# A change to a kernel

A Trainium2 kernel in Tile. Each change is traced through the code before it is run; then its result is given, and at the end why.

## The inputs

From the reference program:

~~~python
kernel_name = 'mk_conv_seq_d2_conv_nchw192_8c7def'
~~~

The reference program's inputs, by name, type and shape:

~~~text
x: float32 [16, 192, 56, 56]
L0_conv_norm1_g: float32 [192]
L0_conv_norm1_b: float32 [192]
L0_conv_qkv_w: float32 [192, 576]
L0_conv_qkv_b: float32 [576]
L0_conv_proj_w: float32 [192, 192]
L0_conv_proj_b: float32 [192]
L0_conv_rel_bias: float32 [169, 6]
L0_conv_norm2_g: float32 [192]
L0_conv_norm2_b: float32 [192]
L0_conv_fc1_w: float32 [192, 768]
L0_conv_fc1_b: float32 [768]
L0_conv_fc2_w: float32 [768, 192]
L0_conv_fc2_b: float32 [192]
L1_conv_w1: float32 [48, 192]
L1_conv_gamma: float32 [48]
L1_conv_beta: float32 [48]
L1_conv_running_mean: float32 [48]
L1_conv_running_var: float32 [48]
L1_conv_w2: float32 [1728, 48]
L1_conv_b2: float32 [1728]
L1_conv_bias: float32 [192]
~~~

## The kernel

This version passes the check below. Parts that the changes do not touch are left out, as marked.

~~~python
from contextlib import ExitStack
import concourse.bass as bass
import concourse.tile as tile
from concourse import mybir
from concourse.masks import make_identity
from concourse._compat import with_exitstack
F32 = mybir.dt.float32
AF = mybir.ActivationFunctionType
ALU = mybir.AluOpType
AX = mybir.AxisListType
DIM, HEADS, HD = 192, 6, 32
G = 3
IMG = 56
NTOK = IMG * IMG
WS, SHIFT = 7, 3
NWIN = IMG // WS
N = WS * WS
UT = NWIN * N
PW = 64 + N
NU = 4
LR = NU * WS
HID = 4 * DIM
NFC = HID // 128
RED = DIM // 4
NTAP = 4
SCALE = HD ** -0.5
EPS = 1e-5
MASKED = -3.0e38
HT = UT // 2
TL = 32
QL = 25
class Keys(tuple):
    pass
def flat(keys):
    return [x for k in keys for x in (k if isinstance(k, Keys) else (k,))]
class Plan:
    def __init__(self):
        self.ops = []
        self.writer, self.readers = {}, {}
    def add(self, eng, dur, fn, reads=(), writes=(), lag=0.0, slack=60.0, by=None):
        i = len(self.ops)
        deps = set()
        reads, writes = flat(reads), flat(writes)
        for k in reads:
            if k in self.writer:
                deps.add(self.writer[k])
        for k in writes:
            if k in self.writer:
                deps.add(self.writer[k])
            deps.update(self.readers.get(k, ()))
        for k in reads:
            self.readers.setdefault(k, []).append(i)
        for k in writes:
            self.writer[k] = i
            self.readers[k] = []
        deps.discard(i)
        self.ops.append((eng, dur, fn, sorted(deps), lag, slack, by))
    def order(self):
# ... lines 59 to 76 left out
        after = [[] for _ in range(n)]
# ... lines 78 to 85 left out
        at = 0
# ... lines 87 to 91 left out
        while done < n:
            best = None
            for e in engines:
                if e == "PE":
                    if at == len(pe) or pe[at] not in waiting[e]:
                        continue
                    i = pe[at]
# ... lines 99 to 151 left out
):
    nc = tc.nc
    B = x.shape[0]
    S = B * NU
    ctx.enter_context(nc.allow_non_contiguous_dma(reason="parameters, once"))
    const = ctx.enter_context(tc.tile_pool(name="const", bufs=1))
    dram = ctx.enter_context(tc.tile_pool(name="dram", bufs=1, space=bass.MemoryType.DRAM))
    rsd = [dram.tile([8, HT], F32, tag=f"rsd{i}", name=f"rsd{i}") for i in range(2)]
    relrows = dram.tile([N, N * HEADS], F32, tag="relrows", name="relrows")
    psp = ctx.enter_context(tc.tile_pool(name="psp", bufs=1, space=bass.MemoryType.PSUM))
    def sb(name, *shape):
        return const.tile(list(shape), F32, tag=name, name=name)
    ps = [psp.tile([128, 2, 512], F32, tag=f"ps{i}", name=f"ps{i}") for i in range(4)]
    plan = Plan()
    add = plan.add
    taken = [0]
    def bank():
        i = taken[0] % 4
        taken[0] += 1
        return ps[i], Keys((("ps", i, 0), ("ps", i, 1)))
    xt = [sb(f"x{i}", 128, G, LR + 1, IMG) for i in range(3)]
    yt = [sb(f"y{i}", 128, LR // 2, IMG) for i in range(2)]
# ... lines 174 to 181 left out
    xs1 = sb("xs1", 128, G, UT)
# ... lines 183 to 186 left out
    kbd = sb("kbd", 128, 2, NWIN, 2, N)
# ... lines 188 to 192 left out
    vb = sb("vb", 128, 2, 8, G, TL)
    o1 = sb("o1", 128, 2, NWIN, N)
    o2 = sb("o2", 128, 2, NWIN // 2, N)
# ... lines 196 to 199 left out
    m2 = sb("m2", 128, HT)
# ... lines 201 to 235 left out
    def P(j):
        return slice(64 * j, 64 * j + 64)
    def X(s):
        b, u = divmod(s, NU)
        return [("x", b % 3, u, i) for i in range(3)]
    def rows(s):
        b, u = divmod(s, NU)
        return xt[b % 3][:, :, 1 + WS * u : 1 + WS * u + WS, :]
    def load(s, by=None, lag=8.0):
        b, u = divmod(s, NU)
        t = xt[b % 3]
# ... lines 247 to 251 left out
        else:
            parts += [(1, 0, IMG - first, first), (1, IMG - first, WS, 0)]
        for h, lo, hi, at in parts:
            def go(h=h, lo=lo, hi=hi, at=at):
                nc.sync.dma_start(
                    t[P(h), :, 1 + WS * u + lo : 1 + WS * u + hi, :],
                    xv[:, :, at : at + hi - lo, :],
                )
            add("SP", 0.2 * (hi - lo), go, writes=[("x", b % 3, u, h) if lo == 0 else ("x", b % 3, u, 2)], lag=lag, by=by)
    def statistics(n, s):
        xv = rows(s).rearrange("p g r c -> p g (r c)")
# ... lines 263 to 269 left out
        for k, src, keys in ((0, xv, X(s)), (1, sq, ["sq"])):
            f = fold[:, n, k]
            def go(src=src, f=f):
                nc.gpsimd.tensor_tensor(f, src[:, 0], src[:, 1], ALU.add)
            def go2(src=src, f=f):
                nc.gpsimd.tensor_tensor(f, f, src[:, 2], ALU.add)
            add("POOL", 1.0, go, keys, [("f", n, k)])
            add("POOL", 1.0, go2, keys + [("f", n, k)], [("f", n, k)])
    def deviations(norms):
        p, pk = bank()
        lanes = slice(64 * norms[0], 64 * norms[-1] + 64)
        def product():
            for k in range(2):
                for n in norms:
                    for h in range(2):
                        c = 64 * n + 32 * h
                        nc.tensor.matmul(
                            p[c : c + 32, k, 0:HT],
                            blk,
                            fold[:, n, k, h * HT : (h + 1) * HT],
                            start=True,
                            stop=True,
                            tile_position=(0, c),
                        )
        keys = [("f", n, k) for n in norms for k in range(2)]
        add("PE", 0.33 * len(norms), product, keys + ["blk"], [pk])
        add(
            "ACT",
            0.4,
            lambda: nc.scalar.activation(m2[lanes], p[lanes, 0, 0:HT], AF.Square),
            [pk],
            ["m2"],
        )
        add(
            "DVE",
            0.36,
            lambda: nc.vector.tensor_tensor(
                m2[lanes], p[lanes, 1, 0:HT], m2[lanes], ALU.subtract
            ),
            [pk, "m2"],
            ["m2"],
        )
        add(
            "ACT",
            0.45,
            lambda: nc.scalar.activation(m2[lanes], m2[lanes], AF.Ln, bias=eps_t[lanes]),
            ["m2", "eps", "table"],
            ["m2"],
        )
        add(
            "ACT",
            0.4,
            lambda: nc.scalar.activation(rs[lanes], m2[lanes], AF.Exp, scale=-0.5),
            ["m2", "table"],
            ["rs"],
        )
# ... lines 326 to 328 left out
        def away():
            lo, hi = 4 * norms[0], 4 * norms[-1] + 4
            nc.sync.dma_start(d[lo:hi], rs[lanes][::16])
        add("SP", 0.65, away, ["rs"], [dk], lag=4.5)
        dv = d.rearrange("(k a) t -> a k t", a=2)
        ks = slice(2 * norms[0], 2 * norms[-1] + 2)
        for ab in range(2):
            def go(ab=ab):
                src = dv[ab, ks].rearrange("(o k) t -> o k t", o=1)
                dst = rb[P(ab)].rearrange("p n (h t) -> p (n h) t", h=2)
                nc.sync.dma_start(dst[:, ks], src.broadcast_to([64, src.shape[1], HT]))
            add("SP", 0.65, go, [dk], [("rb", n, ab) for n in norms], lag=4.0)
    def full_deviations():
        p, pk = bank()
        def product():
            for k in range(2):
                nc.tensor.matmul(p[:, k, 0:UT], full, fold[:, 0, k], start=True, stop=True)
# ... lines 346 to 371 left out
    def RB(n):
        return [("rb", n, ab) for ab in range(2)]
    def scaled1(s):
# ... lines 375 to 380 left out
            def go(g=g):
                nc.gpsimd.tensor_tensor(
                    d[:, g, 0 : nf * N].rearrange("p (w r c) -> p w r c", r=WS, c=WS),
                    xv[:, g, :, cs].rearrange("p r (w c) -> p w r c", c=WS),
                    rv[:, :, cs].rearrange("p r (w c) -> p w r c", c=WS),
                    ALU.mult,
                )
# ... lines 388 to 390 left out
        for lo, hi, at in ((0, WS - SHIFT, IMG - WS + SHIFT), (WS - SHIFT, WS, 0)):
            def go(lo=lo, hi=hi, at=at):
                nc.gpsimd.tensor_tensor(
                    last[:, :, :, lo:hi],
                    xv[:, :, :, at : at + hi - lo],
                    rg[:, :, :, at : at + hi - lo].broadcast_to([128, G, WS, hi - lo]),
                    ALU.mult,
                )
            add("POOL", 0.35, go, X(s) + RB(0), [("xs1", "w", lo)])
    def XS1(s):
        return [("xs1", g) for g in range(G)] + [
            ("xs1", "w", 0),
            ("xs1", "w", WS - SHIFT),
        ]
    def scaled2(s):
        xv = rows(s).rearrange("p g r c -> p g (r c)")
        for g in range(G):
            def go(g=g):
                nc.gpsimd.tensor_tensor(xs2[:, g], xv[:, g], rb[:, 1], ALU.mult)
            add("POOL", 1.05, go, X(s) + RB(1), [("xs2", g)])
    def lhs_qk(ab, g, i):
        return wqkv[P(ab), g, i * 128 : (i + 1) * 128]
    def queries_keys(s, parts):
        d = xs1
        for i in parts:
            p, pk = bank()
            def product(i=i, p=p):
                for g in range(G):
                    for ab in range(2):
                        nc.tensor.matmul(
                            p[:, ab, 0:UT],
                            lhs_qk(ab, g, i),
                            d[P(ab), g, 0:UT],
                            start=(g == 0),
                            stop=(g == G - 1),
                            tile_position=(64 * ab, 0),
                        )
            add("PE", 1.98, product, XS1(s) + ["wqkv"], [pk])
            if i == 0:
                for h, lo, hi in ((0, 0, QL), (1, QL, N)):
                    def go(p=p, h=h, lo=lo, hi=hi):
                        nc.scalar.activation(
                            q128[:, :, :, h, 0 : hi - lo],
                            p[:, :, 0:UT].rearrange("p a (w t) -> p a w t", t=N)[:, :, :, lo:hi],
                            AF.Identity,
                            bias=qbs[:, 0:1],
                            scale=SCALE,
                        )
                    add("ACT", 0.6, go, [pk, "qb", "qpad"], [("q128", h)])
            elif i == 1:
                for h in range(2):
                    def go(p=p, h=h):
                        nc.vector.tensor_scalar(
                            kbd[:, :, :, h, :],
                            p[:, :, 0:UT].rearrange("p a (w t) -> p a w t", t=N),
                            bq[:, 1:2],
                            mask2[:, h : h + 1],
                            ALU.add,
                            ALU.mult,
                        )
                    add("DVE", 1.0, go, [pk, "qb", "mask2"], [("kbd", h)])
            else:
                for ab in range(2):
                    for h, lo, hi in ((0, 0, QL), (1, QL, N)):
                        def go(p=p, ab=ab, h=h, lo=lo, hi=hi):
                            nc.scalar.activation(
                                q2[P(ab), :, h, 0 : hi - lo],
                                p[0:64, ab, 0:UT].rearrange("p (w t) -> p w t", t=N)[:, :, lo:hi],
                                AF.Identity,
                                bias=qbs[0:64, 1:2],
                                scale=SCALE,
                            )
                        add("ACT", 0.4, go, [pk, "qb", "qpad"], [("q2", ab, h)])
                for h in range(2):
                    def go(p=p, h=h):
                        nc.scalar.activation(
                            kbd2[0:64, :, h, :],
                            p[64:128, 0, 0:UT].rearrange("p (w t) -> p w t", t=N),
                            AF.Identity,
                            bias=km[64:128, h : h + 1],
                            scale=mask2[64:128, h : h + 1],
                        )
                    add("ACT", 0.71, go, [pk, "qb", "mask2"], [("kbd2", 0, h)])
                    def go(p=p, h=h):
                        nc.vector.tensor_scalar(
                            kbd2[64:128, :, h, :],
                            p[64:128, 1, 0:UT].rearrange("p (w t) -> p w t", t=N),
                            bq[64:128, 2:3],
                            mask2[64:128, h : h + 1],
                            ALU.add,
                            ALU.mult,
                        )
                    add("DVE", 0.58, go, [pk, "qb", "mask2"], [("kbd2", 1, h)])
    def scores(s):
        last = s % NU == NU - 1
        for j in range(3):
            p, pk = bank()
            def product(j=j, p=p):
                for w in range(NWIN):
                    for i in range(2):
                        if j < 2:
                            a, k = q128[P(i), j, w], kbd[P(i), j, w]
                        else:
                            a, k = q2[P(i), w], kbd2[P(i), w]
                        at = (w // 2) * 2 * N
                        nc.tensor.matmul(
                            p[P(w % 2), i, at : at + 2 * N],
                            a.rearrange("p b c -> p (b c)"),
                            k.rearrange("p h t -> p (h t)"),
                            start=True,
                            stop=True,
                            tile_position=(64 * i, 64 * (w % 2)),
                        )
            if j < 2:
                keys = [("q128", 0), ("q128", 1), ("kbd", 0), ("kbd", 1)]
            else:
                keys = [("q2", ab, h) for ab in range(2) for h in range(2)]
                keys += [("kbd2", ab, h) for ab in range(2) for h in range(2)]
            add("PE", 0.75, product, keys, [pk])
            e = e_t[j]
            ev = e[:, 0 : 16 * N].rearrange("p (k t) -> p k t", t=N)
            def biased(j=j, p=p, ev=ev):
                if j < 2:
                    rel = bt1[:, int(last and j == 1)]
                    rel = rel.rearrange("p i w h t -> p i (w h) t")
                else:
                    rel = bt2[:, 0 : 1 + last].rearrange("p i w h t -> p i (w h) t")
                    if not last:
                        rel = rel.broadcast_to([128, 2, 8, N])
                nc.vector.tensor_tensor(
                    ev.rearrange("p (i k) t -> p i k t", i=2),
                    p[:, :, 0:UT].rearrange("p i (k t) -> p i k t", t=N),
                    rel,
                    ALU.add,
                )
            add("DVE", 0.98, biased, [pk, "bt"], [("e", j)])
            def most(j=j, ev=ev):
                nc.vector.tensor_reduce(top[j], ev, AX.X, ALU.max)
            add("DVE", 0.98, most, [("e", j)], [("top", j)])
            def less(j=j, ev=ev):
                nc.gpsimd.tensor_tensor(
                    ev, ev, top[j].broadcast_to([128, 16, N]), ALU.subtract
                )
            add("POOL", 1.9, less, [("top", j)], [("e", j)])
            def power(j=j, ev=ev):
                nc.scalar.activation(ev, ev, AF.Exp)
            add("ACT", 0.85, power, ["table"], [("e", j)])
            def total(j=j, ev=ev):
                nc.vector.tensor_reduce(tot[j], ev, AX.X, ALU.add)
                nc.vector.reciprocal(tot[j], tot[j])
            add("DVE", 1.25, total, [("e", j)], [("tot", j)])
            def share(j=j, ev=ev):
                nc.gpsimd.tensor_tensor(ev, ev, tot[j].broadcast_to([128, 16, N]), ALU.mult)
            add("POOL", 1.9, share, [("tot", j)], [("e", j)])
    def turn_shares():
        for j in range(3):
            for kb in range(2):
                def turn(kb=kb, j=j):
                    src = e_t[j][:, kb * TL : kb * TL + 16 * N]
                    src = src.rearrange("p (k t) -> p k t", t=N)[:, :, 0:TL]
                    nc.vector.transpose(tt[:, kb, 16 * j : 16 * j + 16], src)
                add("DVE", 0.7, turn, [("e", j), "epad"], [("t", j, kb)])
        def send(name, kb, to, of, qb):
            add(
                "SP",
                0.65,
                lambda: nc.sync.dma_start(pt[to, qb], tt[of, kb]),
                [("t", j, kb) for j in range(3)] + ["ptz"],
                [("pt", name, kb, qb)],
                lag=7.0,
            )
        for kb, n in ((0, TL), (1, 16)):
            for w in range(2):
                for qb in range(2):
                    to, of = 64 * w + TL * kb, 64 * w + TL * qb
                    send(w, kb, slice(to, to + n), slice(of, of + n), qb)
        for qb in range(2):
            send(2, 1, slice(N - 1, 128, 64), slice(TL * qb + 16, 128, 64), qb)
    def PTK():
        return [("pt", i, kb, qb) for kb in range(2) for i in range(2 + kb) for qb in range(2)]
    def values(s):
        cut = kbd.rearrange("p a w h t -> p (a w h t)")[:, 0 : 2 * 8 * G * TL]
        cut = cut.rearrange("p (b w g t) -> p b w g t", b=2, g=G, t=TL)
        ck = [("kbd", 0), ("kbd", 1)]
        xw = xs1.rearrange("p g (w i t) -> p g w i t", i=2, t=N)
        for m in range(G):
            p, pk = bank()
            def product(m=m, p=p):
                for g in range(G):
                    for wh in range(2):
                        for ab in range(2):
                            nc.tensor.matmul(
                                p[P(wh), ab, 0 : 4 * N],
                                wqkv[P(ab), g, 2 * DIM + 64 * m : 2 * DIM + 64 * m + 64],
                                xw[P(ab), g, :, wh],
                                start=(g == 0),
                                stop=(g == G - 1),
                                tile_position=(64 * ab, 64 * wh),
                            )
            add("PE", 0.99, product, XS1(s) + ["wqkv"], [pk])
            for b, n in ((0, TL), (1, N - TL)):
                def keep(m=m, p=p, b=b, n=n):
                    src = p[:, :, 0 : 4 * N].rearrange("p a (w t) -> p a w t", t=N)
                    dst = cut[:, b, :, m, 0:n].rearrange("p (a w) t -> p a w t", a=2)
                    nc.scalar.copy(dst, src[:, :, :, TL * b : TL * b + n])
                add("ACT", 0.45 if b == 0 else 0.36, keep, [pk], ck if m == 0 and b == 0 else [("cut", m, b)])
        done = [("cut", m, b) for m in range(G) for b in range(2)] + ck
        flat_ = "p w g t -> p (w g t)"
        for wh in range(2):
            for i in range(2):
                for b in range(2):
                    def go(wh=wh, i=i, b=b):
                        of, to = 64 * wh + TL * i, 64 * wh + TL * b
                        nc.sync.dma_start(
                            vb[to : to + TL, i].rearrange(flat_),
                            cut[of : of + TL, b].rearrange(flat_),
                        )
                    add("SP", 0.65, go, done, [("vb", wh, i, b)], lag=4.0)
    def turn_values():
        for i in range(2):
            def turn(i=i):
                dst = v.rearrange("p a w (g i c) -> p (a w g) i c", g=G, i=2)[:, :, i]
                nc.vector.transpose(dst, vb[:, i].rearrange("p w g t -> p (w g) t"))
            add("DVE", 1.05, turn, [("vb", wh, i, b) for wh in range(2) for b in range(2)], [("v", i)])
    def weighted(s):
        banks = [bank() for _ in range(3)]
        def product(j):
            p = banks[j][0]
            for t in range(4):
                for h in range(2):
                    for w in range(2):
                        if j < 2:
                            ab, pair, lane = j, t, 64 * h
                            slot, head = 16 * j + h * 8 + pair * 2, 2 * h
                        else:
                            ab, pair, lane = t // 2, 2 * h + t % 2, 64 * h
                            slot, head = 32 + ab * 8 + pair * 2, 4
                        shares = pt[64 * w : 64 * w + N, :, slot : slot + 2, 0:QL]
                        nc.tensor.matmul(
                            p[lane : lane + 64, w, t * 128 : t * 128 + 4 * QL],
                            v[64 * w : 64 * w + N, ab, pair, head * HD : (head + 2) * HD],
                            shares.rearrange("p q k c -> p k q c"),
                            start=True,
                            stop=True,
                            tile_position=(64 * w, lane),
                        )
        for j in range(3):
            p, k = banks[j]
            add(
                "PE",
                0.7,
                lambda j=j: product(j),
                PTK() + [("v", i) for i in range(2)] + ["ptz"],
                [k],
            )
            for i in range(4):
                lanes = slice(TL * i, TL * i + TL)
                at = (i % 2) * 2 * QL
                src = p[lanes].rearrange("p w (t c) -> p w t c", c=128)[:, :, :, at : at + N]
                if j < 2:
                    dst = o1[lanes, j].rearrange("p (t w) c -> p w t c", w=2)
                else:
                    dst = o2[lanes].rearrange("p a (t w) c -> p w (a t) c", w=2)
                if j != 1:
                    add("ACT", 0.5, lambda dst=dst, src=src: nc.scalar.copy(dst, src), [k], [("o", j, i)])
                else:
                    add("DVE", 0.56, lambda dst=dst, src=src: nc.vector.tensor_copy(dst, src), [k], [("o", j, i)])
    def biased_rows(s):
        xv = rows(s).rearrange("p g r c -> p g (r c)")
        for m in range(G):
            add(
                "ACT",
                0.53,
                lambda m=m: nc.scalar.activation(
                    xv[:, m], xv[:, m], AF.Identity, bias=pbt[:, m : m + 1]
                ),
                ["pbt"],
                X(s),
            )
    def projection(s):
        pf, kf = bank()
        pq, kq = bank()
        o1k = [("o", j, i) for j in range(2) for i in range(4)]
        o2k = [("o", 2, i) for i in range(4)]
        flat_ = "p n t -> p (n t)"
        def narrow():
            for m in range(G):
                for ab in range(2):
                    for i, p in ((0, pf), (1, pq)):
                        nc.tensor.matmul(
                            p[P(ab), m // 2, (m % 2) * HT : (m % 2) * HT + HT],
                            wp2[P(i), m * 64 : (m + 1) * 64],
                            o2[P(i), ab].rearrange(flat_),
                            start=False,
                            stop=True,
                            tile_position=(64 * i, 64 * ab),
                            skip_group_check=True,
                        )
        def broad():
            for i, p in ((0, pf), (1, pq)):
                for m in range(G):
                    for ab in range(2):
                        nc.tensor.matmul(
                            p[P(ab), m // 2, (m % 2) * HT : (m % 2) * HT + HT],
                            wp4[:, m * 64 : (m + 1) * 64],
                            o1[:, ab, 4 * i : 4 * i + 4].rearrange(flat_),
                            start=(m % 2 == 0),
                            stop=False,
                            tile_position=(0, 64 * ab),
                            skip_group_check=True,
                        )
# ... lines 702 to 704 left out
        xv = rows(s)
        nw = NWIN // 2
        for p, k, w, at, n, c0, nc_, dur in (
            (pf, kf, 0, SHIFT, nw, 0, WS, 0.37),
            (pq, kq, 0, SHIFT + nw * WS, nw - 1, 0, WS, 0.33),
            (pq, kq, nw - 1, IMG - WS + SHIFT, 1, 0, WS - SHIFT, 0.18),
            (pq, kq, nw - 1, 0, 1, WS - SHIFT, SHIFT, 0.18),
        ):
            for m in range(G):
                def go(p=p, w=w, at=at, n=n, c0=c0, nc_=nc_, m=m):
                    src = p[:, m // 2, (m % 2) * HT : (m % 2) * HT + HT]
                    src = src.rearrange("p (w r c) -> p r w c", r=WS, c=WS)
                    src = src[:, :, w : w + n, c0 : c0 + nc_]
                    xs = xv[:, m, :, at : at + n * nc_].rearrange("p r (w c) -> p r w c", c=nc_)
                    nc.vector.tensor_tensor(xs, src, xs, ALU.add)
                add("DVE", dur, go, [k], X(s))
    def first_layer(s):
        for f in range(NFC):
            p, pk = bank()
            def product(f=f, p=p):
                for g in range(G):
                    for ab in range(2):
                        nc.tensor.matmul(
                            p[:, ab, 0:UT],
                            wf1[P(ab), g, f * 128 : (f + 1) * 128],
                            xs2[P(ab), g],
                            start=(g == 0),
                            stop=(g == G - 1),
                            tile_position=(64 * ab, 0),
                        )
            add("PE", 1.98, product, [("xs2", g) for g in range(G)] + ["wf1"], [pk])
            def go(f=f, p=p):
                nc.scalar.activation(
                    hid[:, f], p[:, :, 0:UT], AF.Gelu, bias=b1f[:, f : f + 1]
                )
# ... lines 740 to 745 left out
            def ends(p=p, g=g):
                nc.vector.scalar_tensor_tensor(
                    xv[:, g],
                    p[:, 0, 0:UT],
                    vecs[:, 5, g : g + 1],
                    xv[:, g],
                    ALU.add,
                    ALU.add,
                    accum_out=sums[b % 2][:, g, u : u + 1],
                )
            for f in range(NFC):
                def product(p=p, g=g, f=f):
                    for ab in range(2):
                        nc.tensor.matmul(
                            p[P(ab), 0, 0:UT],
                            wf2[:, f, g * 64 : (g + 1) * 64],
                            hid[:, f, ab],
                            start=(f == 0),
                            stop=(f == NFC - 1),
                            tile_position=(0, 64 * ab),
                        )
# ... lines 767 to 771 left out
    def mean(b):
        add(
            "DVE",
            0.2,
            lambda: nc.vector.tensor_reduce(pooled, sums[b % 2], AX.X, ALU.add),
            [("sums", b % 2)],
            ["pooled"],
        )
# ... lines 780 to 792 left out
        add("DVE", 1.3, lambda: nc.vector.tensor_reduce(xsum, xv, AX.X, ALU.add), X(s), ["xsum"])
        def go():
            nc.vector.tensor_reduce(pooled, sums[b % 2][:, :, 0 : NU - 1], AX.X, ALU.add)
            nc.vector.tensor_tensor(pooled, pooled, xsum, ALU.add)
            nc.vector.scalar_tensor_tensor(
                pooled, vecs[:, 5], float(UT), pooled, ALU.mult, ALU.add
            )
        add("DVE", 0.5, go, [("sums", b % 2), "xsum", "vecs"], ["pooled"])
        yield
        p, pk = bank()
        def product():
            for g in range(G):
                for f in range(NFC):
                    nc.tensor.matmul(
                        p[0:64, 0, g : g + 1],
                        wf2[:, f, g * 64 : (g + 1) * 64],
                        hsum[:, f : f + 1],
                        start=(f == 0),
                        stop=(f == NFC - 1),
                        tile_position=(0, 0),
                    )
# ... lines 814 to 822 left out
        p, pk = bank()
        def product():
            for g in range(G):
                for ab in range(2):
                    nc.tensor.matmul(
                        p[P(ab), 0, 0:RED],
                        pooled[:, g : g + 1].broadcast_to([128, 64]),
                        w1t[:, g],
                        start=(g == 0),
                        stop=(g == G - 1),
                        tile_position=(0, 64 * ab),
                    )
        add("PE", 0.3, product, ["pooled", "w1t"], [pk])
        def scale():
            nc.vector.tensor_tensor(trow, p[:, 0, 0:RED], bns, ALU.mult)
            nc.vector.tensor_tensor(trow, trow, bnb, ALU.add)
            nc.vector.scalar_tensor_tensor(
                prod,
                trow.rearrange("p (o r) -> p o r", o=1).broadcast_to([128, G * NTAP, RED]),
                0.0,
                w2r.rearrange("p g t r -> p (g t) r"),
                ALU.max,
                ALU.mult,
            )
        add("DVE", 1.2, scale, [pk, "bn", "w2r"], ["sq", "trow"])
        w = wt[b % 2].rearrange("p g t -> p (g t)")
        def fin():
            nc.vector.tensor_reduce(
                w.rearrange("p (k o) -> p k o", o=1), prod, AX.X, ALU.add
            )
            nc.vector.tensor_tensor(w, w, b2t.rearrange("p g t -> p (g t)"), ALU.add)
        add("DVE", 0.9, fin, ["sq", "b2t"], [("wt", b % 2)])
    def halos(b, gs=slice(0, G)):
        sl = b % 3
        t = xt[sl]
        for to, of, row in ((0, 1, LR), (1, 0, LR)):
            def go(to=to, of=of, row=row):
                nc.sync.dma_start(t[P(to), gs, 0, :], t[P(of), gs, row, :])
            add(
                "SP",
                0.65,
                go,
                X(b * NU + NU - 1) if b < B - 1 else [("fin", gs.stop - 1)],
                [("halo", sl, to, g) for g in range(G)[gs]],
                lag=2.5,
            )
    def first_row(b, g, y, yk):
        r = IMG - SHIFT - LR - LR // 2
        add(
            "ACT",
            0.35,
            lambda: nc.scalar.activation(
                y[64:128, r], zero[64:128], AF.Identity, bias=vecs[64:128, 6, g : g + 1]
            ),
            ["vecs", "zero"],
            [yk],
            slack=50.0 if b == B - 1 else 60.0,
        )
    def stores(b, hf, g, y, yk, eng, lag):
        nr = LR // 2
        parts = [(0, 0, nr, SHIFT + nr * hf)]
        first = SHIFT + LR + nr * hf
        n = min(nr, IMG - first)
        parts.append((1, 0, n, first))
        if n < nr:
            parts.append((1, n, nr, 0))
        ch = slice(g * 64, g * 64 + 64)
        q = nc.sync if eng == "SP" else nc.scalar
        for h, lo, hi, at in parts:
            def go(h=h, lo=lo, hi=hi, at=at):
                q.dma_start(out[b, ch, at : at + hi - lo, :], y[P(h), lo:hi])
            add(eng, 0.65, go, [yk], [], lag=lag)
    def conv_product(b, i, unit, uk, room, dk):
        hf, g = pieces[i]
        nr = LR // 2
        src = xt[b % 3][:, g]
        w = wt[b % 2]
        y = hid[:, i].rearrange("p a (r c) -> p (a r) c", c=IMG)
        yk = ("hid", i)
        diag = room.rearrange("p (t c) -> p t c", c=128)
        for t in range(NTAP):
            add(
                "POOL",
                0.35,
                lambda t=t: nc.gpsimd.tensor_scalar(
                    diag[:, t], unit, w[:, g, t : t + 1], None, ALU.mult
                ),
                uk + [("wt", b % 2)],
                dk if t == 0 else [("diag", g, t)],
            )
        p, pk = bank()
        def product():
            for j in range(2):
                o = p[:, j, 0:UT].rearrange("p (r c) -> p r c", c=IMG)
                r0 = nr * hf + j * WS
                prev, same = src[:, r0 : r0 + WS], src[:, r0 + 1 : r0 + 1 + WS]
                for k, (t, dst, s_) in enumerate(
                    (
                        (1, o, prev),
                        (0, o[:, :, 1:], prev[:, :, : IMG - 1]),
                        (2, o[:, :, : IMG - 1], prev[:, :, 1:]),
                        (3, o[:, :, 1:], same[:, :, : IMG - 1]),
                    )
                ):
                    nc.tensor.matmul(
                        dst, diag[:, t], s_, start=(k == 0), stop=(k == NTAP - 1),
                        skip_group_check=True,
                    )
# ... lines 931 to 934 left out
        add(
# ... lines 936 to 943 left out
            [pk, "vecs"],
            [yk],
        )
        if hf == 1:
            first_row(b, g, y, yk)
            r = IMG - SHIFT - LR - nr
            add(
# ... lines 951 to 965 left out
    def conv(b, i, room=()):
# ... lines 967 to 969 left out
        y, yk = yt[yi], ("y", yi)
# ... lines 971 to 994 left out
        for t, dst, s_ in (
            (0, y[:, :, 1:], prev[:, :, : IMG - 1]),
            (2, y[:, :, : IMG - 1], prev[:, :, 1:]),
            (3, y[:, :, 1:], same[:, :, : IMG - 1]),
        ):
            if t == 3 and hf == 1:
                first_row(b, g, y, yk)
            def go(t=t, dst=dst, s_=s_):
                nc.vector.scalar_tensor_tensor(
                    dst, s_, w[:, g, t : t + 1], dst, ALU.mult, ALU.add
                )
# ... lines 1006 to 1010 left out
            def go(t=t, part=part, s_=s_):
                nc.scalar.activation(part, s_, AF.Copy, scale=w[:, g, t : t + 1])
            add("ACT", 1.05, go, keys, part_keys)
            def go(part=part, dst=dst):
                nc.gpsimd.tensor_tensor(dst, dst, part, ALU.add)
            add("POOL", 2.1, go, part_keys, [yk])
        stores(b, hf, g, y, yk, "SP", 4.0 if b == B - 1 else 12.0)
    def table(name):
        add("ACT", 1.3, lambda: nc.scalar.preload_act_table_set(name), [], ["table"])
    def dup(dst, src, keys, q="SP", dur=0.65, by=None):
        eng = nc.sync if q == "SP" else nc.scalar
        for j in range(2):
            add(q, dur, lambda j=j: eng.dma_start(dst(P(j)), src), [], [k + (j,) for k in keys], lag=4.0, by=by)
    def W(ks):
        return [k + (j,) for k in ks for j in range(2)]
    def parameters_first():
        add("DVE", 0.1, lambda: nc.vector.memset(eps_t, EPS), [], ["eps"])
        def blocks():
            nc.vector.memset(blk, 0.0)
            nc.vector.memset(blk[0:64, 0:16], 1.0 / DIM)
            nc.vector.memset(blk[64:128, 16:32], 1.0 / DIM)
            nc.vector.memset(full, 0.0)
            for j in range(2):
                nc.vector.memset(full[P(j), P(j)], 1.0 / DIM)
        add("DVE", 0.3, blocks, [], ["blk"])
        table("natural_log_exp_and_others")
    def small_loads():
        for i, src in enumerate((norm1_g, norm1_b, norm2_g, norm2_b, proj_b, fc2_b, conv_bias)):
# ... lines 1039 to 1043 left out
            )
        def col(dst, src):
            return lambda: nc.scalar.dma_start(dst, src.rearrange("(p o) -> p o", o=1))
        for k, (dst, lo, n) in enumerate(
            (
                (qkb[:, 0:1], 0, 128),
# ... lines 1050 to 1055 left out
        ):
            add("ACT", 0.65, col(dst, qkv_b[lo : lo + n]), [], [("qkbl", k)], lag=3.0)
        add(
            "ACT",
# ... lines 1060 to 1062 left out
            ["f1b"],
            lag=3.0,
        )
    def masks():
        def go():
            nc.vector.memset(mask2, 0.0)
            for i in range(4):
                nc.vector.memset(mask2[i * TL : (i + 1) * TL, i % 2 : i % 2 + 1], 1.0)
        add("DVE", 0.5, go, [], ["mask2"])
        def go():
            nc.gpsimd.memset(q128, 0.0)
            nc.gpsimd.memset(q2, 0.0)
        add("POOL", 1.5, go, [], ["qpad"])
        def go():
            for t in e_t:
                nc.gpsimd.memset(t[:, 16 * N :], 0.0)
        add("POOL", 0.3, go, [], ["epad"])
        def go():
            nc.gpsimd.memset(pt, 0.0)
        add("POOL", 3.0, go, [], ["ptz"])
        add("POOL", 0.2, lambda: nc.gpsimd.memset(zero, 0.0), [], ["zero"])
    def load_qkv():
        wv = qkv_w.rearrange("(g p) n -> p g n", p=64)
        for i, (to, lo, n) in enumerate(
            (
                (0, 0, 128),
                (128, DIM, 128),
                (256, 128, 64),
                (320, DIM + 128, 64),
                (384, 2 * DIM, DIM),
            )
        ):
            dup(
                lambda p, to=to, n=n: wqkv[p, :, to : to + n],
                wv[:, :, lo : lo + n],
                [("wqkvl", i)],
# ... lines 1099 to 1101 left out
    def load_fc1():
        wv = fc1_w.rearrange("(g p) n -> p g n", p=64)
        for g in range(G):
            dup(lambda p, g=g: wf1[p, g], wv[:, g], [("wf1l", g)], dur=1.0)
    def load_proj():
        add("SP", 0.65, lambda: nc.sync.dma_start(wp4, proj_w[0:128, :]), [], [("wpl", 2)], lag=4.0)
        dup(lambda p: wp2[p], proj_w[128:DIM, :], [("wpl",)])
    def load_fc2():
        wv = fc2_w.rearrange("(f p) n -> p f n", p=128)
        for i in range(3):
            fs = slice(2 * i, 2 * i + 2)
            add(
                "SP",
                1.0,
                lambda fs=fs: nc.sync.dma_start(wf2[:, fs], wv[:, fs]),
                [],
                [("wf2", i)],
                lag=5.0,
            )
    def scaled_g():
        for n in range(2):
            add(
                "DVE",
                0.15,
                lambda n=n: nc.vector.tensor_scalar(
                    gs[:, n], vecs[:, 2 * n], 1.0 / DIM, None, ALU.mult
                ),
                W([("vec", 2 * n)]),
                [("gs", n)],
            )
    def fold_weights(n, w, raw, done, widths, chunks):
        p, pk = bank()
# ... lines 1134 to 1166 left out
        def centre(g, i):
            lo = sum(widths[:i])
            wd = widths[i]
            nc.vector.scalar_tensor_tensor(
                w[:, g, lo : lo + wd],
                w[:, g, lo : lo + wd],
                vecs[:, 2 * n, g : g + 1],
                pm[:, i, 0:wd],
                ALU.mult,
                ALU.subtract,
            )
# ... lines 1178 to 1191 left out
        p, pk = fold_weights(0, wqkv, [("wqkvl", i) for i in range(5)], "wqkv", (2 * DIM, DIM), chunks)
        kb = [("qkbl", k) for k in range(6)]
        def biases():
            nc.vector.tensor_tensor(bq, p[:, 0, 0:3], qkb, ALU.add)
            nc.vector.tensor_scalar(qbs[:, 0:1], bq[:, 0:1], SCALE, None, ALU.mult)
            nc.vector.tensor_scalar(qbs[0:64, 1:2], bq[0:64, 2:3], SCALE, None, ALU.mult)
            nc.vector.tensor_tensor(
                km[64:128], mask2[64:128], bq[64:128, 2:3].broadcast_to([64, 2]), ALU.mult
            )
            nc.vector.tensor_tensor(bv[:, 0:1], p[:, 0, 3:4], bv[:, 0:1], ALU.add)
            nc.vector.tensor_tensor(bv[0:64, 1:2], p[0:64, 0, 4:5], bv[0:64, 1:2], ALU.add)
        add("DVE", 1.0, biases, [pk, "mask2"] + kb, ["qb", "bv"])
    def fold_proj():
        p, pk = bank()
        def go():
            for m in range(G):
                for ab in range(2):
                    o = p[P(ab), 0, m : m + 1]
                    cols = slice(m * 64, m * 64 + 64)
                    nc.tensor.matmul(
                        o, wp4[:, cols], bv[:, 0:1], start=True, stop=False,
                        tile_position=(0, 64 * ab), skip_group_check=True,
                    )
                    nc.tensor.matmul(
                        o, wp2[0:64, cols], bv[0:64, 1:2], start=False, stop=True,
                        tile_position=(0, 64 * ab), skip_group_check=True,
                    )
# ... lines 1219 to 1228 left out
        p, pk = fold_weights(1, wf1, [("wf1l", g) for g in range(G)], "wf1", (2 * DIM, 2 * DIM), chunks)
# ... lines 1230 to 1243 left out
    def biases_of_positions():
        def zeros():
            nc.gpsimd.memset(rel_r, 0.0)
            nc.gpsimd.memset(mask_t, 0.0)
# ... lines 1248 to 1263 left out
            def go(yq=yq):
                nc.sync.dma_start(
                    relrows[yq * WS : yq * WS + WS].rearrange("b (y t) -> b y t", y=WS),
                    bass.AP(
                        rel_bias.tensor,
                        yq * side * HEADS,
                        [[HEADS, WS], [side * HEADS, WS], [1, WS * HEADS]],
                    ),
                )
# ... lines 1273 to 1276 left out
                def go(w=w, i=i, lo=lo, n=n):
                    to = 64 * w + TL * i
                    nc.sync.dma_start(
                        rel_r[to : to + n].rearrange("p k h -> p (k h)"), relrows[lo : lo + n]
                    )
# ... lines 1282 to 1285 left out
        for r in range(2):
            for hp in range(3):
                for e, lo, hi in ((0, 0, 3), (1, 3, 4)):
                    def go(r=r, hp=hp, e=e, lo=lo, hi=hi):
                        n = hi - lo
                        dst = bt1[:, r, hp, lo:hi] if hp < 2 else bt2[:, r, lo:hi]
                        a = rel[:, 2 * hp : 2 * hp + 2, :].rearrange("p (o h) k -> p o h k", o=1)
                        m = mask_t[:, r, e, :].rearrange("p (o h k) -> p o h k", o=1, h=1)
                        nc.vector.tensor_tensor(
                            dst,
                            a.broadcast_to([128, n, 2, N]),
                            m.broadcast_to([128, n, 2, N]),
                            ALU.add,
                        )
# ... lines 1300 to 1343 left out
        p, pk = bank()
        add("POOL", 1.0, lambda: make_identity(nc, ident), [], ["ident"])
        def go():
            for g in range(G):
                nc.tensor.transpose(
                    p[:, 0, g * RED : (g + 1) * RED],
                    w1n[:, g].rearrange("p j c -> p (j c)"),
                    ident[:RED, :RED],
                )
# ... lines 1353 to 1362 left out
        def go():
            nc.scalar.activation(bns, bnr[:, 3], AF.Ln, bias=eps_t)
            nc.scalar.activation(bns, bns, AF.Exp, scale=-0.5)
        add("ACT", 0.7, go, [("bnl", 3), "eps", "table", ("hid", 4)], ["bns0"])
        def go():
            nc.vector.tensor_tensor(bns, bns, bnr[:, 0], ALU.mult)
            nc.vector.tensor_tensor(bnb, bnr[:, 2], bns, ALU.mult)
            nc.vector.tensor_tensor(bnb, bnr[:, 1], bnb, ALU.subtract)
# ... lines 1371 to 1379 left out
    def has(s):
        return 0 <= s < S
# ... lines 1382 to 1481 left out
_INS = [
# ... lines 1483 to 1505 left out
_OUTS = [((16, DIM, IMG, IMG), "float32")]
def _window_masks():
    import numpy as np
    late = np.arange(WS) >= WS - SHIFT
    ys, xs = np.repeat(late, WS), np.tile(late, WS)
# ... lines 1511 to 1521 left out
def kernel(**inputs):
# ... lines 1523 to 1529 left out
    for name, value in [(n, inputs[n]) for n in _INS] + [("win_mask", _window_masks())]:
        a = _np.ascontiguousarray(value)
        arrays[f"in_{name}_dram"] = a
        args.append(
            nc.dram_tensor(
# ... lines 1535 to 1537 left out
    for i, (shape, dtype) in enumerate(_OUTS):
        dt = _mybir.dt.from_np(_np.dtype(dtype))
        args.append(nc.dram_tensor(f"out_{i}_dram", shape, dt, kind="ExternalOutput").ap())
# ... lines 1541 to 1545 left out
~~~

## The check

Each version is built for the chip and then run in the instruction-level simulator with its race detector on. The run must end, and the outputs must be finite and agree with the reference within bounds. A version can fail by a data race, a semaphore race, a deadlock, NaN or inf, wrong values, a read of memory that it has not written, or a refusal by the build. The simulator fills memory that was never written with NaN and refuses most reads of bytes that still belong to an earlier tile. Tile gives a tile its slot at its first write; tiles of one tag take their slots in the order in which the code first writes them, while other ready work may be reordered; a deadlock over slots is found when the kernel is built.

## Change 1, to the kernel above

~~~diff
--- before.py
+++ after.py
@@ -307,7 +307,7 @@
                 m2[lanes], p[lanes, 1, 0:HT], m2[lanes], ALU.subtract
             ),
             [pk, "m2"],
-            ["m2"],
+            ["m2", "variance"],
         )
         add(
             "ACT",
@@ -486,20 +486,20 @@
         for j in range(3):
             p, pk = bank()
             def product(j=j, p=p):
-                for w in range(NWIN):
+                for w in (0, 4, 1, 5, 2, 6, 3, 7):
                     for i in range(2):
                         if j < 2:
                             a, k = q128[P(i), j, w], kbd[P(i), j, w]
                         else:
                             a, k = q2[P(i), w], kbd2[P(i), w]
-                        at = (w // 2) * 2 * N
+                        at = (w % 4) * 2 * N
                         nc.tensor.matmul(
-                            p[P(w % 2), i, at : at + 2 * N],
+                            p[P(w // 4), i, at : at + 2 * N],
                             a.rearrange("p b c -> p (b c)"),
                             k.rearrange("p h t -> p (h t)"),
                             start=True,
                             stop=True,
-                            tile_position=(64 * i, 64 * (w % 2)),
+                            tile_position=(64 * i, 64 * (w // 4)),
                         )
             if j < 2:
                 keys = [("q128", 0), ("q128", 1), ("kbd", 0), ("kbd", 1)]
@@ -523,7 +523,7 @@
                     rel,
                     ALU.add,
                 )
-            add("DVE", 0.98, biased, [pk, "bt"], [("e", j)])
+            add("DVE", 0.98, biased, [pk, "bt"] + ["variance"] * (j == 0), [("e", j)])
             def most(j=j, ev=ev):
                 nc.vector.tensor_reduce(top[j], ev, AX.X, ALU.max)
             add("DVE", 0.98, most, [("e", j)], [("top", j)])
@@ -569,10 +569,14 @@
     def PTK():
         return [("pt", i, kb, qb) for kb in range(2) for i in range(2 + kb) for qb in range(2)]
     def values(s):
-        cut = kbd.rearrange("p a w h t -> p (a w h t)")[:, 0 : 2 * 8 * G * TL]
-        cut = cut.rearrange("p (b w g t) -> p b w g t", b=2, g=G, t=TL)
-        ck = [("kbd", 0), ("kbd", 1)]
-        xw = xs1.rearrange("p g (w i t) -> p g w i t", i=2, t=N)
+        n = 8 * G * TL
+        if s < 3:
+            cut = [y.rearrange("p r c -> p (r c)")[:, 0:n] for y in yt]
+            ck = [("y", 0), ("y", 1)]
+        else:
+            cut = kbd.rearrange("p a w h t -> p (a w h t)")
+            cut = [cut[:, b * n : (b + 1) * n] for b in range(2)]
+            ck = [("kbd", 0), ("kbd", 1)]
         for m in range(G):
             p, pk = bank()
             def product(m=m, p=p):
@@ -582,7 +586,7 @@
                             nc.tensor.matmul(
                                 p[P(wh), ab, 0 : 4 * N],
                                 wqkv[P(ab), g, 2 * DIM + 64 * m : 2 * DIM + 64 * m + 64],
-                                xw[P(ab), g, :, wh],
+                                xs1[P(ab), g, wh * 4 * N : (wh + 1) * 4 * N],
                                 start=(g == 0),
                                 stop=(g == G - 1),
                                 tile_position=(64 * ab, 64 * wh),
@@ -591,7 +595,8 @@
             for b, n in ((0, TL), (1, N - TL)):
                 def keep(m=m, p=p, b=b, n=n):
                     src = p[:, :, 0 : 4 * N].rearrange("p a (w t) -> p a w t", t=N)
-                    dst = cut[:, b, :, m, 0:n].rearrange("p (a w) t -> p a w t", a=2)
+                    dst = cut[b].rearrange("p (a w g t) -> p a w g t", a=2, g=G, t=TL)
+                    dst = dst[:, :, :, m, 0:n]
                     nc.scalar.copy(dst, src[:, :, :, TL * b : TL * b + n])
                 add("ACT", 0.45 if b == 0 else 0.36, keep, [pk], ck if m == 0 and b == 0 else [("cut", m, b)])
         done = [("cut", m, b) for m in range(G) for b in range(2)] + ck
@@ -602,8 +607,7 @@
                     def go(wh=wh, i=i, b=b):
                         of, to = 64 * wh + TL * i, 64 * wh + TL * b
                         nc.sync.dma_start(
-                            vb[to : to + TL, i].rearrange(flat_),
-                            cut[of : of + TL, b].rearrange(flat_),
+                            vb[to : to + TL, i].rearrange(flat_), cut[b][of : of + TL]
                         )
                     add("SP", 0.65, go, done, [("vb", wh, i, b)], lag=4.0)
     def turn_values():
@@ -623,7 +627,7 @@
                             ab, pair, lane = j, t, 64 * h
                             slot, head = 16 * j + h * 8 + pair * 2, 2 * h
                         else:
-                            ab, pair, lane = t // 2, 2 * h + t % 2, 64 * h
+                            ab, pair, lane = w ^ h, t, 64 * h
                             slot, head = 32 + ab * 8 + pair * 2, 4
                         shares = pt[64 * w : 64 * w + N, :, slot : slot + 2, 0:QL]
                         nc.tensor.matmul(
@@ -648,9 +652,9 @@
                 at = (i % 2) * 2 * QL
                 src = p[lanes].rearrange("p w (t c) -> p w t c", c=128)[:, :, :, at : at + N]
                 if j < 2:
-                    dst = o1[lanes, j].rearrange("p (t w) c -> p w t c", w=2)
+                    dst = o1[lanes, j].rearrange("p (w t) c -> p w t c", w=2)
                 else:
-                    dst = o2[lanes].rearrange("p a (t w) c -> p w (a t) c", w=2)
+                    dst = o2[lanes]
                 if j != 1:
                     add("ACT", 0.5, lambda dst=dst, src=src: nc.scalar.copy(dst, src), [k], [("o", j, i)])
                 else:
@@ -675,12 +679,13 @@
         flat_ = "p n t -> p (n t)"
         def narrow():
             for m in range(G):
-                for ab in range(2):
-                    for i, p in ((0, pf), (1, pq)):
+                for i in range(2):
+                    for w, p in ((0, pf), (1, pq)):
+                        ab = w ^ i
                         nc.tensor.matmul(
                             p[P(ab), m // 2, (m % 2) * HT : (m % 2) * HT + HT],
                             wp2[P(i), m * 64 : (m + 1) * 64],
-                            o2[P(i), ab].rearrange(flat_),
+                            o2[P(i), w].rearrange(flat_),
                             start=False,
                             stop=True,
                             tile_position=(64 * i, 64 * ab),
@@ -887,11 +892,12 @@
         if n < nr:
             parts.append((1, n, nr, 0))
         ch = slice(g * 64, g * 64 + 64)
-        q = nc.sync if eng == "SP" else nc.scalar
         for h, lo, hi, at in parts:
-            def go(h=h, lo=lo, hi=hi, at=at):
+            to = eng if b < B - 1 else ("SP", "ACT")[h]
+            q = nc.sync if to == "SP" else nc.scalar
+            def go(q=q, h=h, lo=lo, hi=hi, at=at):
                 q.dma_start(out[b, ch, at : at + hi - lo, :], y[P(h), lo:hi])
-            add(eng, 0.65, go, [yk], [], lag=lag)
+            add(to, 0.65, go, [yk], [], lag=lag)
     def conv_product(b, i, unit, uk, room, dk):
         hf, g = pieces[i]
         nr = LR // 2
~~~

### Trace

1. The diff, hunk by hunk.
 - `deviations`: the DVE subtract also writes plan key "variance".
 - `scores`: window w moves from PSUM half `w % 2`, slot `w // 2` to half `w // 4`, slot `w % 4`. The tile position follows, and the issue order becomes 0,4,1,5,2,6,3,7.
 - `biased`: for j == 0 it also reads "variance".
 - `values`, staging: `cut` becomes a list of two [128, 768] views. They lie in `yt[0]`, `yt[1]` for s < 3 and in `kbd` otherwise, and `ck` follows.
 - `values`, operand: the moving operand is `xs1[P(ab), g, wh*196:(wh+1)*196]`, and `keep` and the DMA use `cut[b]`.
 - `weighted`: for j == 2, `ab = w ^ h`, `pair = t`. The copies to `o1` and `o2` change their window order.
 - `narrow`: loops over (i, w) with `ab = w ^ i`.
 - `stores`: in the last image, part h = 0 goes on SP and h = 1 on ACT.

2. Can "variance" make a cycle in the plan? `Plan.add` takes dependencies only from `self.writer` and `self.readers`, which hold earlier indices. Every edge points backwards. The body of `order` is partly left out, but the new edges form no cycle.

3. `scores` by hand.
 - w=0: half 0, columns 0:98. w=4: half 1, columns 0:98. w=5: half 1, 98:196. w=7: half 1, 294:392.
 - Eight windows fill 2 halves × 4 slots, within 392 of 512 columns.
 - Row tile `64*i` always writes bank i, so the two row tiles never share a bank.

4. Does the position bias still fit? `bt1[:, r, hp, lo:hi]` gives slots 0..2 mask e=0 and slot 3 mask e=1.
 - Formerly slot 3 held w=6 (half 0) and w=7 (half 1). Now it holds w=3 and w=7.
 - Only w=7 wraps by column, and it stays in half 1, slot 3. Windows 3 and 6 both need no column mask in half 0.
 - `_window_masks` is partly left out, but an unchanged table that served w=6 serves w=3.

5. `values`, arithmetic. `xs1` is window-major, so wh=0 takes windows 0..3 and wh=1 takes 4..7, matching `scores`. The row tile is ab and the bank is ab. `cut[b]` splits as a=2, w=4, g=3, t=32, which is 768. `yt` holds 14*56 = 784 and `kbd` 1568, of which 1536 are used. Rebinding `n` in the later loop comes after the list is built. Shapes agree.

6. Plan order around `yt`. All eight DMAs read `done`, which includes `ck`, so a later conv writing ("y", i) waits for them. The keeps other than (m=0, b=0) write only ("cut", m, b), and those wait for the previous unit's DMAs. The first `conv` needs image 0, whose units end at s=3. No visible user of `yt` is overwritten.

7. Who wrote the bytes that the DMA reads? `for b, n in ((0, TL), (1, N - TL))` with `dst = dst[:, :, :, m, 0:n]`.
 - b=0: n=32. Over m=0,1,2 and eight (a, w) slots, every one of the 768 elements of `yt[0]` is written.
 - b=1: n=17. Each 32-element group of `yt[1]` gets t=0..16. Elements 17..31 of the group stay untouched, 15 × 24 = 360 elements per partition.
 - The DMA reads the whole row: `cut[b][of : of + TL]`, 768 elements.
 
 Before, those gaps fell inside `kbd`. The `tensor_scalar` ops for h=0 and h=1 had filled it completely in the same unit, so the gaps held stale but written numbers. At s=0 the gaps are in `yt[1]`.

8. Is there a writer of `yt[1]` before s=0? `masks()` clears `mask2`, `q128`, `q2`, the tail of each `e_t`, `pt` and `zero`, but not `yt`. `parameters_first` fills `eps_t`, `blk` and `full`. The printed use of `yt` is in `conv` (`y, yk = yt[yi], ("y", yi)`), which needs a finished image. The declarations after `xs1` and parts of `biases_of_positions` and `fold_weights` are left out. An alias of staging data on `yt` cannot be excluded, but no printed line shows one. On the printed lines the 360 elements were never written.

9. Where would the unwritten values go? To `vb[to:to+32, i]` with b=1, columns t=17..31. `nc.vector.transpose` puts them on `v` partitions 64*wh + 49..63. `weighted` takes `v[64*w : 64*w + N]`, 49 rows, so the outputs never use them. Final values would be unharmed. The DMA's read of unwritten bytes, and the DVE read of the copied filler, still happen at s=0, 1 and 2.

10. `weighted`.
 - j<2: window `4*w + t`, written to `o1` with "(w t)", which is natural order.
 - j=2, w=0,h=0: ab=0, windows 0..3 to lane 0, bank 0. w=0,h=1: ab=1, lane 64, bank 0. w=1,h=0: ab=1, lane 0, bank 1. w=1,h=1: ab=0, lane 64, bank 1.
 - All four (ab, half) pairs are covered. `o2[P(h), w, t]` holds image half w^h, window 4w+t, and the shapes [32, 2, 4, 49] match.
 - The row tile is w and the bank is w.

11. `narrow`. (i,w) = (0,0) writes pf P(0), (0,1) writes pq P(1), (1,0) writes pf P(1) and (1,1) writes pq P(0). Each meets the same half and tokens as `broad`. Now both row tiles enter one bank of pf; is that a collision? The Trainium skill's PSUM page reports the measured TensorE collision for different row tiles in one bank × quadrant. Its quoted guide is stricter and speaks of the whole bank. Here each bank × quadrant keeps a single row tile: pf P(0) only row 0, pf P(1) only row 1, pq the reverse. By the measured form there is no overlap; by the stricter wording a risk remains.

12. `stores`. `q` is bound as a default and `to` is passed at once. Both SP and ACT may issue DMAs, and both parts read `yk`, so later writers of `y` still wait. Nothing is lost.

13. Weighing. The window remapping is consistent from scores through projection. Met first, on every schedule of s=0, is the DMA of `cut[1]`, which reads 360 elements per partition of `yt[1]` with no visible writer. Second and only possible is the row-tile sharing in `narrow`. Unless a hidden alias filled `yt[1]`, the forecast is a refused read of unwritten memory.

Verdict before the run: it reads memory that it has not written, or goes out of bounds (chance of passing: 42 in 100).

### Result

The version read memory that it had not written, or went out of bounds.

~~~text
RuntimeError: Attempt to read data for sbuf tensor y1_74 (id: 10) accessed memory that's partially uninitialized
~~~

## Trying a fix

Step 7 found this fault, and step 8 the missing writer. The message's tensor `y1_74` is `yt[1]`; "partially uninitialized" matches its 360 unwritten filler elements per partition, read by the DMA of `cut[1]`. The number 74 and id 10 are only labels.

~~~diff
--- before.py
+++ after.py
@@ -574,4 +574,12 @@
             cut = [y.rearrange("p r c -> p (r c)")[:, 0:n] for y in yt]
             ck = [("y", 0), ("y", 1)]
+            if s == 0:
+                add(
+                    "POOL",
+                    0.8,
+                    lambda: nc.gpsimd.memset(cut[1], 0.0),
+                    [],
+                    [("y", 1)] + [("cut", m, 1) for m in range(G)],
+                )
         else:
             cut = kbd.rearrange("p a w h t -> p (a w h t)")
~~~

The memset writes all 768 elements of `cut[1]` before the copies of s=0. Its three `("cut", m, 1)` keys matter, because those copies do not all write `("y", 1)`. The filler stays written for s=1 and s=2, and no space is added. A left-out early user of `yt`, or a second fault in the remapping or the row-tile order of `narrow`, remains the risk; the hand-checked indices make passing more likely. Chance of passing: 77 in 100.

The patched version passed the check.

The pass confirms that the unwritten filler was what stopped the run; the patched version was not run on a chip. The patch quiets the check, since no used value changes, and adds one POOL memset with its waits. "before the copies of s=0" is too wide: the copies for b=0, m=1 and m=2 share no key with it. `masks` could hold the memset instead, with the same four keys, if no left-out line uses `yt` early.

## Why change 1 failed

The deciding rule, that a `dma_start` must find every byte of its source written, padding included, comes from the stated check and the message. The same gap stood in the passing kernel, but `cut` lay in `kbd`, and both `kbd[:, :, :, h, :]` writes had filled all its elements in that unit. By the code, a chip would only copy leftover bytes that nothing uses, so only the checker objects (not run).

The trace in hindsight. Steps 7 and 9 hold and decide the case: the first counts the gap, the second follows the filler to partitions that nothing uses. Step 8 had to leave open a hidden writer of `yt[1]`; the result settles that none covered the gap. Step 4 rests partly on the left-out `_window_masks`, and steps 2 and 6 on left-out parts of `order` and `conv`. Step 11 left a doubt about two row tiles in one bank of `pf` and `pq`. The patched version still has that order in `narrow`, so the check accepts it, which settles nothing about a chip.

To carry over. When staging moves from a buffer that other writes fill completely to another buffer, compare the elements written per group with the elements that the next copy reads, padding included, at the first use.
